# Reordering the transpose-and-multiply phase: the high/low split of each adjacency tile runs one tile earlier, and the next group's raw-tile work follows at a shorter distance

A Trainium2 kernel in raw Bass, reviewed for correctness before it was run.

## The reference

~~~python
import numpy as np
import jax
import jax.numpy as jnp
def _softmax(x, axis=-1):
    return jax.nn.softmax(x, axis=axis)
def _gelu(x):
    return jax.nn.gelu(x, approximate=True)
def _silu(x):
    return jax.nn.silu(x)
def _sigmoid(x):
    return jax.nn.sigmoid(x)
def _layernorm(x, axis=-1, eps=1e-05):
    m = jnp.mean(x, axis=axis, keepdims=True)
    v = jnp.var(x, axis=axis, keepdims=True)
    return (x - m) / jnp.sqrt(v + eps)
def _scatter_add(tgt, idx, src, axis=0):
    return tgt.at[idx].add(src)
def _segment_sum(src, seg, n):
    return jax.ops.segment_sum(src, seg, n)
kernel_name = 'mk_adj_preln_d4_adj_r2_98d958'
def setup_inputs(seed: int=0):
    np.random.seed(seed)
    _w = jnp.asarray
    def _rec_inputs():
        import jax
        import jax.numpy as jnp
        _gk = jax.random.key(seed)
        x = 0.0001732 + 1 * jax.random.normal(jax.random.fold_in(_gk, 1), (5120, 64), jnp.float32)
        _a = jax.random.bernoulli(jax.random.fold_in(_gk, 2), 0.0015625, (5120, 5120))
        _af = _a.astype(jnp.float32)
        _af = _af * jax.random.uniform(jax.random.fold_in(_gk, 3), (5120, 5120), jnp.float32, 0.05, 0.02)
        adj = _af
        return (x, adj)
    x, adj = _rec_inputs()
    def _L0_gnn_setup():
        import jax, jax.numpy as jnp
        import numpy as np
        N_USERS = 2048
        N_ITEMS = 3072
        EMB = 64
        LN_EPS = 1e-05
        key = jax.random.key(seed)
        ks = jax.random.split(key, 10)
        N = N_USERS + N_ITEMS
        ego = jax.random.normal(ks[0], (N, EMB), jnp.float32)
        adj = (jax.random.uniform(ks[1], (N, N), jnp.float32) < 0.01).astype(jnp.float32) * 0.02
        xav = float(np.sqrt(6.0 / (EMB + EMB)))
        W_u = jax.random.uniform(ks[2], (EMB, EMB), jnp.float32, -xav, xav)
        W_i = jax.random.uniform(ks[3], (EMB, EMB), jnp.float32, -xav, xav)
        diag_u = jax.random.uniform(ks[4], (N_USERS,), jnp.float32, 0.99, 1.01)
        diag_i = jax.random.uniform(ks[5], (N_ITEMS,), jnp.float32, 0.99, 1.01)
        par_u = jax.random.uniform(ks[6], (2,), jnp.float32, 0.0, 0.99)
        par_i = jax.random.uniform(ks[7], (2,), jnp.float32, 0.0, 0.99)
        ln_gamma = jnp.ones((EMB,), jnp.float32)
        ln_beta = jnp.zeros((EMB,), jnp.float32)
        return {'ego_embeddings': ego, 'adj': adj, 'W_u': W_u, 'diag_u': diag_u, 'par_u': par_u, 'W_i': W_i, 'diag_i': diag_i, 'par_i': par_i, 'ln_gamma': ln_gamma, 'ln_beta': ln_beta}
    _L0_gnn_all = _L0_gnn_setup()
    _L0_gnn_in = {k: v for k, v in _L0_gnn_all.items() if k in ('W_u', 'diag_u', 'par_u', 'W_i', 'diag_i', 'par_i', 'ln_gamma', 'ln_beta')}
    del _L0_gnn_all
    def _L1_gnn_setup():
        import jax, jax.numpy as jnp
        import numpy as np
        N = 8192
        D = 64
        key = jax.random.key(seed)
        kx, ka = jax.random.split(key)
        x = jax.random.normal(kx, (N, D), dtype=jnp.float32)
        adj = jax.random.uniform(ka, (N, N), dtype=jnp.float32)
        return {'x': x, 'adj': adj}
    _L1_gnn_all = _L1_gnn_setup()
    _L1_gnn_in = {k: v for k, v in _L1_gnn_all.items() if k in ()}
    del _L1_gnn_all
    def _L2_gnn_setup():
        import jax, jax.numpy as jnp
        import numpy as np
        N, F_IN, F_OUT, K = (8192, 64, 64, 3)
        key = jax.random.key(seed)
        k1, k2, k3, k4 = jax.random.split(key, 4)
        x = jax.random.normal(k1, (N, F_IN), dtype=jnp.float32)
        L_tilde = jax.random.normal(k2, (N, N), dtype=jnp.float32) / np.float32(np.sqrt(N))
        stdv = 1.0 / np.sqrt(F_OUT)
        weights = jax.random.uniform(k3, (K + 1, F_IN, F_OUT), dtype=jnp.float32, minval=-stdv, maxval=stdv)
        bias = jax.random.uniform(k4, (F_OUT,), dtype=jnp.float32, minval=-stdv, maxval=stdv)
        return {'x': x, 'L_tilde': L_tilde, 'weights': weights, 'bias': bias}
    _L2_gnn_all = _L2_gnn_setup()
    _L2_gnn_in = {k: v for k, v in _L2_gnn_all.items() if k in ('weights', 'bias')}
    del _L2_gnn_all
    def _L3_gnn_setup():
        import jax, jax.numpy as jnp
        import numpy as np
        N = 5000
        DIN = 64
        DOUT = 64
        key = jax.random.key(seed)
        kx, ka, kw = jax.random.split(key, 3)
        x = jax.random.normal(kx, (N, DIN), dtype=jnp.float32)
        u = jax.random.uniform(ka, (N, N), dtype=jnp.float32)
        adj = (u < 0.01).astype(jnp.float32)
        adj = jnp.maximum(adj, adj.T) * (1.0 - jnp.eye(N, dtype=jnp.float32))
        W = jax.random.normal(kw, (DIN, DOUT), dtype=jnp.float32) * (1.0 / np.sqrt(DIN))
        b = jnp.zeros((DOUT,), dtype=jnp.float32)
        return {'x': x, 'adj_matrix': adj, 'W': W, 'b': b}
    _L3_gnn_all = _L3_gnn_setup()
    _L3_gnn_in = {k: v for k, v in _L3_gnn_all.items() if k in ('W', 'b')}
    del _L3_gnn_all
    return {'x': x, 'adj': adj, 'L0_gnn_W_u': _L0_gnn_in['W_u'], 'L0_gnn_diag_u': _L0_gnn_in['diag_u'], 'L0_gnn_par_u': _L0_gnn_in['par_u'], 'L0_gnn_W_i': _L0_gnn_in['W_i'], 'L0_gnn_diag_i': _L0_gnn_in['diag_i'], 'L0_gnn_par_i': _L0_gnn_in['par_i'], 'L0_gnn_ln_gamma': _L0_gnn_in['ln_gamma'], 'L0_gnn_ln_beta': _L0_gnn_in['ln_beta'], 'L2_gnn_weights': _L2_gnn_in['weights'], 'L2_gnn_bias': _L2_gnn_in['bias'], 'L3_gnn_W': _L3_gnn_in['W'], 'L3_gnn_b': _L3_gnn_in['b']}
def reference(x, adj, L0_gnn_W_u, L0_gnn_diag_u, L0_gnn_par_u, L0_gnn_W_i, L0_gnn_diag_i, L0_gnn_par_i, L0_gnn_ln_gamma, L0_gnn_ln_beta, L2_gnn_weights, L2_gnn_bias, L3_gnn_W, L3_gnn_b):
    import jax
    import jax.numpy as jnp
    def _L0_gnn_ref(ego_embeddings, adj, W_u, diag_u, par_u, W_i, diag_i, par_i, ln_gamma, ln_beta):
        import jax, jax.numpy as jnp
        import numpy as np
        N_USERS = 2048
        N_ITEMS = 3072
        EMB = 64
        LN_EPS = 1e-05
        nu = diag_u.shape[0]
        res = ego_embeddings
        ego_u = ego_embeddings[:nu]
        ego_i = ego_embeddings[nu:]
        u = par_u[0] * par_u[1] * (diag_u[:, None] * ego_u @ W_u) + ego_u
        i = par_i[0] * par_i[1] * (diag_i[:, None] * ego_i @ W_i) + ego_i
        e = jnp.concatenate([u, i], axis=0)
        h = adj @ (adj.T @ e)
        mu = jnp.mean(h, axis=-1, keepdims=True)
        var = jnp.var(h, axis=-1, keepdims=True)
        out = (h - mu) * jax.lax.rsqrt(var + LN_EPS) * ln_gamma + ln_beta + res
        return out
    def _L1_gnn_ref(x, adj):
        import jax, jax.numpy as jnp
        import numpy as np
        N = 8192
        D = 64
        return jnp.matmul(adj, x)
    def _L2_gnn_ref(x, L_tilde, weights, bias):
        import jax, jax.numpy as jnp
        import numpy as np
        N, F_IN, F_OUT, K = (8192, 64, 64, 3)
        T_prev = x
        out = T_prev @ weights[0]
        T_curr = L_tilde @ x
        out = out + T_curr @ weights[1]
        for k in range(2, K + 1):
            T_next = 2.0 * (L_tilde @ T_curr) - T_prev
            out = out + T_next @ weights[k]
            T_prev, T_curr = (T_curr, T_next)
        return out + bias
    def _L3_gnn_ref(x, adj_matrix, W, b):
        import jax, jax.numpy as jnp
        import numpy as np
        N = 5000
        DIN = 64
        DOUT = 64
        n = adj_matrix.shape[0]
        a = adj_matrix + jnp.eye(n, dtype=adj_matrix.dtype)
        degree = jnp.sum(a, axis=1)
        d_is = jnp.power(degree, -0.5)
        d_is = jnp.where(jnp.isinf(d_is), 0.0, d_is)
        a_norm = d_is[:, None] * a * d_is[None, :]
        h = x @ W + b
        out = jnp.maximum(a_norm @ h, 0.0)
        return out
    h = jnp.maximum(_layernorm(x, axis=-1), 0.0)
    x = x + _L0_gnn_ref(h, adj, L0_gnn_W_u, L0_gnn_diag_u, L0_gnn_par_u, L0_gnn_W_i, L0_gnn_diag_i, L0_gnn_par_i, L0_gnn_ln_gamma, L0_gnn_ln_beta)
    h = jnp.maximum(_layernorm(x, axis=-1), 0.0)
    x = x + _L1_gnn_ref(h, adj)
    h = jnp.maximum(_layernorm(x, axis=-1), 0.0)
    x = x + _L2_gnn_ref(h, adj, L2_gnn_weights, L2_gnn_bias)
    h = jnp.maximum(_layernorm(x, axis=-1), 0.0)
    x = x + _L3_gnn_ref(h, adj, L3_gnn_W, L3_gnn_b)
    return x
_drawn_inputs = setup_inputs
def setup_inputs(seed=0):
    import zlib
    import numpy as np
    out = dict(_drawn_inputs(seed))
    spreads = {'L0_gnn_ln_gamma': (1.0, 0.2), 'L0_gnn_ln_beta': (0.0, 0.1), 'L3_gnn_b': (0.0, 0.292)}
    factors = {'L0_gnn_diag_u': 8.0, 'L0_gnn_diag_i': 8.0}
    for name, (base, spread) in spreads.items():
        noise = np.random.default_rng([zlib.crc32(name.encode()), seed]).standard_normal(out[name].shape)
        drawn = base * np.exp(spread * noise) if base else spread * noise
        out[name] = jnp.asarray(drawn.astype(out[name].dtype))
    for name, factor in factors.items():
        out[name] = (out[name] * factor).astype(out[name].dtype)
    return out
~~~

## The kernel before

This version passed the check below.

Parts that the change does not touch are left out, as marked.

~~~python
import concourse.bass as bass
from concourse import mybir
from contextlib import ExitStack
import numpy as np
F32 = mybir.dt.float32
F32R = mybir.dt.float32r
ALU = mybir.AluOpType
ACT = mybir.ActivationFunctionType
AX = mybir.AxisListType
P = 128
N = 5120
D = 64
U = 2048
B = 512
SUB = B // P
NB = N // B
NT = N // P
HALVES = 2
HS = SUB // HALVES
PASSES = 5
SLOTS = 4
LAG = 2
AHEAD = 3
OWN_BANKS = 3
EPS = 1e-5
RD = SUB * D
class Chain:
    def __init__(self, eng, sem):
        self.eng, self.sem, self.n = eng, sem, 0
    def step(self, ins):
        ins.then_inc(self.sem, 1)
        self.n += 1
        self.eng.wait_ge(self.sem, self.n)
WEIGH = [(5,), (3,), (3,), (3, 7), ()]
MAKE = [(4,), (), (2,), (2, 7, 9), ()]
SPLIT = [5, 3, 3, 10, None]
class Plan:
    def __init__(self):
        self.tiles = []
        self.step_tile = []
        self.rows = []
        self.ended = {}
        self.row_no = {}
        self.end_step = {}
        self.first_own, self.last_own, self.first_dual, self.last_dual = {}, {}, {}, {}
        self.dual_rows = []
        self.has_part = set()
        ready = {(0, m): 0 for m in range(NB)}
        turns = set()
        covered = {(0, m): set() for m in range(NB)}
        for p in range(PASSES):
            order = list(range(NB)) if p % 2 == 0 else list(range(NB))[::-1]
            cols = {m: [k for k in order if k not in covered[p, m]] for m in order}
            late = order[0] if p else None
            seq = []
            head = order[:OWN_BANKS] if p else []
            seq += [(m, k) for m in head for k in cols[m] if k != late]
            seq += [(m, k) for m in head for k in cols[m] if k == late]
            seq += [(m, k) for m in order if m not in head for k in cols[m]]
            left = {m: len(cols[m]) for m in order}
            for m in order:
                covered[p + 1, m] = set()
            for m, k in seq:
                while ready[p, k] > len(self.step_tile) or \
                        left[m] == 1 and turns & {len(self.step_tile) + d for d in WEIGH[p]}:
                    self.step_tile.append(None)
                step, n = len(self.step_tile), len(self.tiles)
                dual = p + 1 < PASSES and ready.get((p + 1, k), 1 << 30) <= step + LAG
                self.step_tile.append(n)
                self.tiles.append((p, m, k, dual))
                self.first_own.setdefault((p, m), n)
                self.last_own[p, m] = n
                if dual:
                    covered[p + 1, m].add(k)
                    if (p + 1, m) not in self.first_dual:
                        self.first_dual[p + 1, m] = n
                        self.dual_rows.append((p + 1, m))
                    self.last_dual[p + 1, m] = n
                left[m] -= 1
                if left[m] == 0:
                    turns |= {step + d for d in WEIGH[p]}
                    self.row_no[p, m] = len(self.rows)
                    self.end_step[p, m] = step
                    self.ended.setdefault(step, []).append(len(self.rows))
                    self.rows.append((p, m))
                    if SPLIT[p] is not None:
                        ready[p + 1, m] = step + SPLIT[p]
        self.tile_step = {n: s for s, n in enumerate(self.step_tile) if n is not None}
        self.steps = len(self.step_tile) + 6
        self.step_tile += [None] * 6
        turns = sorted((self.end_step[p, m] + d, self.row_no[p, m], j)
                       for (p, m) in self.rows for j, d in enumerate(WEIGH[p]))
        self.weigh_no = {(r, j): q for q, (_, r, j) in enumerate(turns)}
        self.own_no, self.dual_no, count = {}, {}, 0
        for s, n in enumerate(self.step_tile):
            if n is not None:
                count += 1
                self.own_no[n] = count
            n = self.step_tile[s - LAG] if s >= LAG else None
            if n is not None and self.tiles[n][3]:
                count += 1
                self.dual_no[n] = count
# ... lines 103 to 117 left out
def gnn_stack(nc, x_d, adj_d, wu_d, du_d, pu_d, wi_d, di_d, pi_d, gam_d, bet_d, w2_d, b2_d, w3_d, b3_d, out_d):
    plan = Plan()
    ctx = ExitStack()
    with ctx:
        def sb(name, shape, dt=F32, stack=ctx):
            return stack.enter_context(nc.sbuf_tensor(name, shape, dt))
        def sem(name):
            return ctx.enter_context(nc.semaphore(name))
        adj_t = nc.dram_tensor("adj_t", (NB, NB, P, SUB, B), F32, kind="Internal").ap()
        whole = [sb(f"whole{s}", [P, SUB, B]) for s in range(2)]
        high = [sb(f"high{s}", [P, SUB, B], F32R) for s in range(2)]
        low = [sb(f"low{s}", [P, SUB, B], F32R) for s in range(2)]
        X = sb("X", [P, NT, D])
        E = sb("E", [P, NT, D])
        R = sb("R", [P, NT, D])
# ... lines 133 to 149 left out
        with ExitStack() as early:
            raw = sb("raw", [P, NB, SUB, B], F32, early)
            h_acc = sb("h_acc", [P, NB, B], F32, early)
            S = sb("S", [P, NT, D], F32, early)
            ego_t = [sb(f"ego_t{i}", [D, B], F32, early) for i in range(2)]
            sq_early = [sb(f"sq_early{i}", [P, SUB, D], F32, early) for i in range(2)]
        whole += [sb(f"whole{s}", [P, SUB, B]) for s in range(2, SLOTS)]
        high += [sb(f"high{s}", [P, SUB, B], F32R) for s in range(2, SLOTS)]
        low += [sb(f"low{s}", [P, SUB, B], F32R) for s in range(2, SLOTS)]
        part = sb("part", [P, NB, B])
        y_sb = [sb(f"y_sb{i}", [P, B]) for i in range(2)]
# ... lines 161 to 166 left out
        turned = [ctx.enter_context(nc.psum_tensor(f"turned{h}", [P, HS, B], F32)) for h in range(HALVES)]
        acc = [ctx.enter_context(nc.psum_tensor(f"acc{i}", [P, B], F32)) for i in range(2)]
        aux = [ctx.enter_context(nc.psum_tensor(f"aux{i}", [P, B], F32)) for i in range(2)]
# ... lines 170 to 181 left out
        half_copied = sem("half_copied")
        high_ready = sem("high_ready")
        low_ready = sem("low_ready")
        used = sem("used")
        deg_summed = sem("deg_summed")
        h_added = sem("h_added")
        t_done = sem("t_done")
        t_high = sem("t_high")
# ... lines 190 to 224 left out
        WEIGHTS = [(w2[:, 0, :],), (w2[:, 1, :],), (w2[:, 2, :],), (w2[:, 3, :], w3[:, :]), ()]
        SOURCE = [(E,), (R,), (E,), (R, R), ()]
        MADE = [E, R, E, E]
        LN_START = [("start", m) for m in range(NB)]
        LN_H = [x for i in range(NB + 2) for x in ((("h", i),) if i < NB else ()) + ((("x", i - 2),) if i >= 2 else ())]
        LN_PASS = [(p, m) for p, m in plan.rows if p in (0, 3)]
        LN_NO = {x: i for i, x in enumerate(LN_START + LN_H + LN_PASS)}
# ... lines 232 to 240 left out
        N_STEPS = plan.steps
        DUAL_NO = {row: i for i, row in enumerate(plan.dual_rows)}
        TOTAL_TILES = NB * NB
        block = ctx.enter_context(nc.Block())
        @block.sync
        def _(sp):
# ... lines 247 to 249 left out
            def store(g, m):
                sp.wait_ge(half_copied, g * (NB * 2) + (2 * m + 2))
                src = whole[m % 2][:, :, :].rearrange("p a n -> p (a n)")
                dst = adj_t_v[:, m, g] if isinstance(g, int) else \
                    adj_t_v[:, m, bass.ds(g, 1), :].rearrange("p g n -> p (g n)")
                sp.dma_start(dst, src).then_inc(stored[m % 2], 16)
            def load_next(g, m):
                sp.wait_ge(deg_summed, g * NB + (m + 1))
                src = adj_v[:, m, :, g + 1, :] if isinstance(g, int) else \
                    adj_v[:, m, :, bass.ds(g + 1, 1), :].rearrange("p a g k -> p a (g k)")
                sp.dma_start(raw[:, m], src).then_inc(raw_in[m], 16)
# ... lines 261 to 271 left out
            for n, (p, m, k, dual) in enumerate(plan.tiles):
                if n >= SLOTS:
                    sp.wait_ge(low_ready, TOTAL_TILES + n - SLOTS + 1)
                elif n < 2:
                    sp.wait_ge(low_ready, TOTAL_TILES)
                sp.dma_start(whole[n % SLOTS][:, :, :].rearrange("p a n -> p (a n)"), adj_t_v[:, m, k]) \
                    .then_inc(whole_in[n % SLOTS], 16)
        @block.tensor
        def _(pe):
            def multiply(v, slot, bank, start, stop):
                for i in range(SUB):
                    for piece in (high, low):
                        last = nc.tensor.matmul(bank, v[:, i, :], piece[slot][:, i, :],
                                                start=start and i == 0 and piece is high,
                                                stop=stop and i == SUB - 1 and piece is low)
                return last
            pe.wait_ge(made, 3)
            for m in range(NB + 1):
# ... lines 290 to 296 left out
                if m >= 1:
# ... lines 298 to 303 left out
                    for a in range(SUB):
                        last = nc.tensor.matmul(aux[1][:, a * D:(a + 1) * D], ego_t[r % 2][:, a * P:(a + 1) * P],
                                                w_in[:, 0 if r * B < U else 1, :], start=True, stop=True)
                    last.then_inc(ego_mult, 1)
            def turn(g, m):
                for h in range(HALVES):
                    if not (isinstance(g, int) and g * NB + m == 0):
                        pe.wait_ge(half_copied, g * (NB * 2) + (2 * m + h - 1))
                    for b in range(HS):
# ... lines 313 to 317 left out
            def products_for_t(g, m):
                pe.wait_ge(raw_in[m], g * 16 + 16)
                for a in range(SUB):
                    for b in range(SUB):
                        last = nc.tensor.matmul(aux[0][:, b * D:(b + 1) * D], raw[:, m, a, b * P:(b + 1) * P],
                                                E[:, m * SUB + a, :], start=(m == 0 and a == 0 and b == 0),
                                                stop=(m == NB - 1 and a == SUB - 1), skip_group_check=True)
                if m == NB - 1:
                    last.then_inc(t_done, 1)
            def group(g, followed=True):
                first = isinstance(g, int) and g == 0
                for m in range(NB):
                    if m + 1 < NB:
                        turn(g, m + 1)
                    if m == 0:
                        pe.wait_ge(t_ready, g + 1)
                    pe.wait_ge(low_ready, g * NB + (m + 1))
                    if not (first and m < 2):
                        pe.wait_ge(h_added, g * NB + (m - 1))
                    multiply(t_cur, m % 2, acc[m % 2][:, :], True, True).then_inc(used, 1)
                    if followed and m >= AHEAD:
                        products_for_t(g + 1, m - AHEAD)
                if followed:
                    turn(g, NB)
                    for m in range(NB - AHEAD, NB):
                        products_for_t(g + 1, m)
            pe.wait_ge(ego_copied, NB)
# ... lines 345 to 349 left out
            with pe.Fori(1, NB - 1) as g:
                group(g)
            group(NB - 1, followed=False)
            pe.wait_ge(h_added, TOTAL_TILES)
            for m in range(NB):
                if m >= 2:
# ... lines 356 to 361 left out
            def aux_read(pe, r):
# ... lines 363 to 367 left out
                elif p in (2, 3):
                    pe.wait_ge(rows_ready, features_made(r, 0))
                else:
                    pe.wait_ge(y_read, r - 3 * NB + 1)
            for s in range(N_STEPS):
                n = plan.step_tile[s]
                if n is not None:
                    p, m, k, dual = plan.tiles[n]
                    pe.wait_ge(low_ready, TOTAL_TILES + n + 1)
                    pe.wait_ge(feats_ready, k + 1 if p == 0 else NB + plan.row_no[p - 1, k] + 1)
                    first, last_one = plan.first_own[p, m] == n, plan.last_own[p, m] == n
                    number = NB * p + (m if p % 2 == 0 else NB - 1 - m)
                    if first and number >= OWN_BANKS:
                        pe.wait_ge(y_saved, number - OWN_BANKS + 1)
                    multiply(feats[p % 2][:, of(k)], n % SLOTS, own_bank[number % OWN_BANKS], first, last_one) \
# ... lines 383 to 389 left out
                                                fold[:, :], start=True, stop=True)
                    last.then_inc(y_rows, 1)
                for r, j in plan.turns_at(s):
                    q, (p, m) = plan.weigh_no[r, j], plan.rows[r]
                    if p == 1:
                        pe.wait_ge(y_copied, r - NB + 1)
                    else:
                        pe.wait_ge(rows_ready, features_made(r, j))
                    if q >= 1:
                        pe.wait_ge(feat_copied, q)
                    for a in range(SUB):
                        last = nc.tensor.transpose(aux[1][0:D, a * P:(a + 1) * P], SOURCE[p][j][:, m * SUB + a, :], ident[:, :])
                    last.then_inc(feat_turned, 1)
                for r, j in plan.turns_at(s, 1):
                    q, (p, m) = plan.weigh_no[r, j], plan.rows[r]
                    pe.wait_ge(feat_copied, q + 1)
                    if q >= 1:
                        pe.wait_ge(mult_read, q)
                    for a in range(SUB):
                        last = nc.tensor.matmul(weighed[:, a, :], feat_t[q % 2][:, a * P:(a + 1) * P], WEIGHTS[p][j],
                                                start=True, stop=True)
                    last.then_inc(feat_mult, 1)
                n = plan.step_tile[s - LAG] if s >= LAG else None
                if n is not None and plan.tiles[n][3]:
                    p, m, k, _ = plan.tiles[n]
                    row = (p + 1, m)
                    i = DUAL_NO[row]
                    pe.wait_ge(feats_ready, NB + plan.row_no[p, k] + 1)
                    first, last_one = plan.first_dual[row] == n, plan.last_dual[row] == n
                    if first and i >= 2:
                        pe.wait_ge(part_saved, i - 1)
                    multiply(feats[(p + 1) % 2][:, of(k)], n % SLOTS, dual_bank[i % 2], first, last_one) \
                        .then_inc(multiplied, 1)
        @block.scalar
        def _(act):
            chain = Chain(act, act_step)
            for dst, src in ((w_in[:, 0, :], wu_d), (w_in[:, 1, :], wi_d), (w3[:, :], w3_d),
                             (w2[:, :, :], w2_d.rearrange("k i o -> i k o"))):
                act.dma_start(dst, src).then_inc(weights_in, 16)
            for dst, src in ((diag[:, 0:U // P], du_d.rearrange("(t p) -> p t", p=P)),
                             (diag[:, U // P:NT], di_d.rearrange("(t p) -> p t", p=P)),
                             (par[:, 0:2], pu_d.partition_broadcast(P)), (par[:, 2:4], pi_d.partition_broadcast(P)),
                             (gam[:, :], gam_d.partition_broadcast(P)), (bet[:, :], bet_d.partition_broadcast(P)),
                             (b2[:, :], b2_d.partition_broadcast(P)), (b3[:, :], b3_d.partition_broadcast(P))):
                act.dma_start(dst, src, allow_slow_non_contiguous=True).then_inc(vectors_in, 16)
            def square(row, v, out):
                act.wait_ge(centred, LN_NO[row] + 1)
                nc.scalar.activation(out, v, ACT.Square).then_inc(squared, 1)
            def copy_ego(m):
                act.wait_ge(ego_turned, m + 1)
                if m >= 2:
                    act.wait_ge(ego_mult, m - 1)
                nc.scalar.activation(ego_t[m % 2][:, :], aux[0][0:D, :], ACT.Copy).then_inc(ego_copied, 1)
            for m in range(NB + 2):
                if m < NB:
                    square(("start", m), R[:, of(m), :], sq_early[m % 2][:, :, :])
                if m >= 2:
                    copy_ego(m - 2)
            def copy_turned(g, m):
                for h in range(HALVES):
                    act.wait_ge(half_turned, g * (NB * 2) + (2 * m + h + 1))
                    if h == 0 and not (isinstance(g, int) and g * NB + m < 2):
                        act.wait_ge(stored[m % 2], g * (16 * NB // 2) + 16 * (m // 2))
                        act.wait_ge(low_ready, g * NB + (m - 1))
                    nc.scalar.activation(whole[m % 2][:, h * HS:(h + 1) * HS, :], turned[h][:, :, :],
                                         ACT.Copy).then_inc(half_copied, 1)
            def take_high(g, m):
                act.wait_ge(half_copied, g * (NB * 2) + (2 * m + 2))
                if not (isinstance(g, int) and g * NB + m < 2):
                    act.wait_ge(used, g * NB + (m - 1))
                nc.scalar.activation(high[m % 2][:, :, :], whole[m % 2][:, :, :], ACT.Copy).then_inc(high_ready, 1)
            def take_t_high(g):
                act.wait_ge(t_done, g + 1)
                if not isinstance(g, int) or g > 0:
                    act.wait_ge(used, g * NB)
                nc.scalar.activation(t_cur[:, :, 0:D], aux_rows[0], ACT.Copy).then_inc(t_high, 1)
            def group(g, followed=True):
                for m in range(NB):
                    take_high(g, m)
                    if m + 1 < NB or followed:
                        copy_turned(g, m + 1)
                if followed:
                    take_t_high(g + 1)
            copy_turned(0, 0)
            take_t_high(0)
            group(0)
            with act.Fori(1, NB - 1) as g:
                group(g)
            group(NB - 1, followed=False)
            for i in range(NB + 5):
                if i < NB:
                    square(("h", i), E[:, of(i), :], sq[i % 2][:, :, :])
                if 0 <= i - 2 < NB:
                    square(("x", i - 2), E[:, of(i - 2), :], cen[i % 2][:, :, :])
                if 0 <= i - 4 < NB:
                    act.wait_ge(rows_ready, i - 4 + 1)
                    nc.scalar.activation(feats[0][:, of(i - 4), 0:D], R[:, of(i - 4), :], ACT.Copy).then_inc(upper_ready, 1)
            for s in range(N_STEPS):
                n = plan.step_tile[s]
                if n is not None:
                    slot = n % SLOTS
                    act.wait_ge(whole_in[slot], 16 * (n // SLOTS + 1))
                    if n >= SLOTS:
                        act.wait_ge(multiplied, plan.used_no(n - SLOTS))
                    nc.scalar.activation(high[slot][:, :, :], whole[slot][:, :, :], ACT.Copy).then_inc(high_ready, 1)
                for i in plan.part_saved_in.get(s, []):
                    p, m = plan.dual_rows[i]
                    act.wait_ge(multiplied, plan.dual_no[plan.last_dual[p, m]])
                    act.wait_ge(y_saved, plan.row_no[p - 1, m] + 1)
                    nc.scalar.activation(part[:, m, :], dual_bank[i % 2], ACT.Copy).then_inc(part_saved, 1)
                for r in plan.rows_at(s, 3, 1):
                    p, m = plan.rows[r]
                    act.wait_ge(y_rows, r + 1)
                    nc.scalar.activation(R[:, of(m), :], aux_rows[0], ACT.Copy).then_inc(y_copied, 1)
                    nc.scalar.activation(feats[0][:, of(m), 0:D], aux_rows[0], ACT.Copy).then_inc(upper_ready, 1)
                for r in plan.rows_at(s, 3, 0) + plan.rows_at(s, 6, 3):
                    square(plan.rows[r], cen[r % 2][:, :, :], sq[r % 2][:, :, :])
                for r in plan.rows_at(s, 5, 0) + plan.rows_at(s, 3, 2) + plan.rows_at(s, 10, 3):
                    p, m = plan.rows[r]
                    act.wait_ge(rows_ready, features_made(r, len(MAKE[p]) - 1))
                    nc.scalar.activation(feats[(p + 1) % 2][:, of(m), 0:D], MADE[p][:, of(m), :], ACT.Copy).then_inc(upper_ready, 1)
                for r, j in plan.turns_at(s, 2):
                    q = plan.weigh_no[r, j]
                    act.wait_ge(feat_turned, q + 1)
                    if q >= 2:
                        act.wait_ge(feat_mult, q - 1)
                    nc.scalar.activation(feat_t[q % 2][:, :], aux[1][0:D, :], ACT.Copy).then_inc(feat_copied, 1)
                for r in plan.rows_at(s, 4, 4):
                    p, m = plan.rows[r]
                    i = r - 4 * NB
                    act.wait_ge(out_ready, i + 1)
                    act.dma_start(out_v[:, m], out_rows[i % 2][:, :, :]).then_inc(out_stored[i % 2], 16)
            for i in range(2):
                act.wait_ge(out_stored[i], 16 * NB // 2)
        @block.vector
        def _(dve):
            chain = Chain(dve, dve_step)
            stt = nc.vector.scalar_tensor_tensor
            def centre(row, v, m, out):
                chain.step(nc.vector.tensor_reduce(total[:, of(m)], v, AX.X, ALU.add))
                stt(out, over_features(total[:, of(m)]), -1.0 / D, v, ALU.mult, ALU.add).then_inc(centred, 1)
            def variance(row, squares, m):
                dve.wait_ge(squared, LN_NO[row] + 1)
                chain.step(nc.vector.tensor_reduce(rstd[:, of(m)], squares, AX.X, ALU.add))
                nc.vector.tensor_scalar(rstd[:, of(m)], rstd[:, of(m)], 1.0 / D, EPS, ALU.mult, ALU.add).then_inc(var_ready, 1)
            def relu_norm(row, c, m, out):
                dve.wait_ge(pow_ready, LN_NO[row] + 1)
                return stt(out, c, 0.0, over_features(rstd[:, of(m)]), ALU.max, ALU.mult)
            dve.wait_ge(x_in, 16)
            for i in range(NB + 4):
                if i < NB:
                    centre(("start", i), X[:, of(i), :], i, R[:, of(i), :])
                if 0 <= i - 1 < NB:
                    variance(("start", i - 1), sq_early[(i - 1) % 2][:, :, :], i - 1)
                if 0 <= i - 2 < NB:
                    m = i - 2
                    chain.step(relu_norm(("start", m), R[:, of(m), :], m, R[:, of(m), :]))
                    if m == 0:
                        dve.wait_ge(vectors_in, 16 * 8)
                        chain.step(nc.vector.tensor_tensor(par[:, 0:1], par[:, 0:1], par[:, 1:2], ALU.mult))
                        chain.step(nc.vector.tensor_tensor(par[:, 2:3], par[:, 2:3], par[:, 3:4], ALU.mult))
                    nc.vector.tensor_tensor(S[:, of(m), :], R[:, of(m), :], over_features(diag[:, of(m)]),
                                            ALU.mult).then_inc(ego_ready, 1)
                if 0 <= i - 4 < NB:
                    m = i - 4
                    dve.wait_ge(ego_mult, m + 1)
                    stt(E[:, of(m), :], aux_rows[1], par[:, 0:1] if m * B < U else par[:, 2:3], R[:, of(m), :],
                        ALU.mult, ALU.add).then_inc(e_ready, 1)
            def sum_rows(g, m):
                dve.wait_ge(raw_in[m], g * 16 + 16)
                out = deg_part[:, of(m), g] if isinstance(g, int) else \
                    deg_part[:, of(m), bass.ds(g, 1)].rearrange("p a g -> p (a g)")
                nc.vector.tensor_reduce(out, raw[:, m], AX.X, ALU.add).then_inc(deg_summed, 1)
            def take_t_rest(g):
                dve.wait_ge(t_high, g + 1)
                nc.vector.tensor_tensor(t_cur[:, :, D:2 * D], aux_rows[0], t_cur[:, :, 0:D].bitcast(F32),
                                        ALU.subtract).then_inc(t_ready, 1)
            def add_h(g, m):
                dve.wait_ge(used, g * NB + (m + 1))
                if isinstance(g, int) and g == 0:
                    ins = nc.vector.tensor_copy(h_acc[:, m, :], acc[m % 2][:, :])
                else:
                    ins = nc.vector.tensor_tensor(h_acc[:, m, :], acc[m % 2][:, :], h_acc[:, m, :], ALU.add)
                ins.then_inc(h_added, 1)
            def group(g, followed=True):
                for m in range(NB):
                    dve.wait_ge(high_ready, g * NB + (m + 1))
                    nc.vector.tensor_tensor(low[m % 2][:, :, :], whole[m % 2][:, :, :],
                                            high[m % 2][:, :, :].bitcast(F32), ALU.subtract).then_inc(low_ready, 1)
                    if m >= 1:
                        if m == 1 and not (isinstance(g, int) and g == 0):
                            dve.wait_ge(h_added, g * NB)
                        add_h(g, m - 1)
                    if followed and m >= AHEAD:
                        sum_rows(g + 1, m - AHEAD)
                add_h(g, NB - 1)
                if followed:
                    for m in range(NB - AHEAD, NB):
                        if m == NB - 1:
                            take_t_rest(g + 1)
                        sum_rows(g + 1, m)
            for m in range(NB):
                sum_rows(0, m)
            take_t_rest(0)
            group(0)
            with dve.Fori(1, NB - 1) as g:
                group(g)
            group(NB - 1, followed=False)
            dve.wait_ge(deg_summed, TOTAL_TILES)
            nc.vector.tensor_reduce(dis[:, :], deg_part[:, :, :], AX.X, ALU.add).then_inc(deg_ready, 1)
            for i in range(NB + 5):
                if i < NB:
                    dve.wait_ge(h_rows, i + 1)
                    chain.step(nc.vector.tensor_reduce(total[:, of(i)], aux_rows[i % 2], AX.X, ALU.add))
                    stt(E[:, of(i), :], over_features(total[:, of(i)]), -1.0 / D, aux_rows[i % 2],
                        ALU.mult, ALU.add).then_inc(centred, 1)
                if 0 <= i - 1 < NB:
                    variance(("h", i - 1), sq[(i - 1) % 2][:, :, :], i - 1)
                if 0 <= i - 2 < NB:
                    m = i - 2
                    dve.wait_ge(pow_ready, LN_NO["h", m] + 1)
                    e, x = E[:, of(m), :], X[:, of(m), :]
                    chain.step(nc.vector.tensor_tensor(e, e, over_features(rstd[:, of(m)]), ALU.mult))
                    chain.step(nc.vector.tensor_tensor(e, e, over_nodes(gam), ALU.mult))
                    chain.step(nc.vector.tensor_tensor(e, e, over_nodes(bet), ALU.add))
                    chain.step(nc.vector.tensor_tensor(e, e, R[:, of(m), :], ALU.add))
                    chain.step(nc.vector.tensor_tensor(x, x, e, ALU.add))
                    centre(("x", m), x, m, e)
                if 0 <= i - 3 < NB:
                    variance(("x", i - 3), cen[(i - 3) % 2][:, :, :], i - 3)
                if 0 <= i - 4 < NB:
                    m = i - 4
                    relu_norm(("x", m), E[:, of(m), :], m, R[:, of(m), :]).then_inc(rows_ready, 1)
                if 0 <= i - 5 < NB:
                    m = i - 5
                    dve.wait_ge(upper_ready, m + 1)
                    nc.vector.tensor_tensor(feats[0][:, of(m), D:2 * D], R[:, of(m), :],
                                            feats[0][:, of(m), 0:D].bitcast(F32), ALU.subtract).then_inc(feats_ready, 1)
            def take_rest(r):
                p, m = plan.rows[r]
                dve.wait_ge(upper_ready, NB + r + 1)
                nc.vector.tensor_tensor(feats[(p + 1) % 2][:, of(m), D:2 * D], MADE[p][:, of(m), :],
                                        feats[(p + 1) % 2][:, of(m), 0:D].bitcast(F32), ALU.subtract).then_inc(feats_ready, 1)
            for s in range(N_STEPS):
                n = plan.step_tile[s]
                if n is not None:
                    slot = n % SLOTS
                    dve.wait_ge(high_ready, TOTAL_TILES + n + 1)
                    nc.vector.tensor_tensor(low[slot][:, :, :], whole[slot][:, :, :], high[slot][:, :, :].bitcast(F32),
                                            ALU.subtract).then_inc(low_ready, 1)
                for r in plan.rows_at(s, 10, 3):
                    take_rest(r)
                for r in plan.rows_at(s, 9, 3):
                    p, m = plan.rows[r]
                    dve.wait_ge(feat_mult, plan.weigh_no[r, 1] + 1)
                    g = E[:, of(m), :]
                    nc.vector.tensor_tensor(g, weighed, over_nodes(b3), ALU.add).then_inc(mult_read, 1)
                    dve.wait_ge(mult_read, plan.weigh_no[r, 1] + 1)
                    dve.wait_ge(dis_ready, 1)
                    nc.vector.tensor_tensor(g, g, over_features(dis[:, of(m)]), ALU.mult).then_inc(rows_ready, 1)
                for r in plan.rows_at(s, 7, 3):
                    p, m = plan.rows[r]
                    relu_norm((p, m), cen[r % 2][:, :, :], m, R[:, of(m), :]).then_inc(rows_ready, 1)
                for r in plan.rows_at(s, 6, 3):
                    variance(plan.rows[r], sq[r % 2][:, :, :], plan.rows[r][1])
                for r, j in plan.turns_at(s, 2):
                    p, m = plan.rows[r]
                    if j == 0:
                        q = plan.weigh_no[r, j]
                        dve.wait_ge(feat_mult, q + 1)
                        nc.vector.tensor_tensor(X[:, of(m), :], weighed, X[:, of(m), :], ALU.add).then_inc(mult_read, 1)
                        dve.wait_ge(mult_read, q + 1)
                        if p == 3:
                            centre((p, m), X[:, of(m), :], m, cen[r % 2][:, :, :])
                for r in plan.rows_at(s, 5, 0):
                    take_rest(r)
                for r in plan.rows_at(s, 4, 0):
                    p, m = plan.rows[r]
                    relu_norm((p, m), cen[r % 2][:, :, :], m, E[:, of(m), :]).then_inc(rows_ready, 1)
                    chain.step(nc.vector.tensor_tensor(X[:, of(m), :], X[:, of(m), :], over_nodes(b2), ALU.add))
                for r in plan.rows_at(s, 3, 0):
                    variance(plan.rows[r], sq[r % 2][:, :, :], plan.rows[r][1])
                for r in plan.rows_at(s, 3, 1):
                    m = plan.rows[r][1]
                    dve.wait_ge(upper_ready, NB + r + 1)
                    nc.vector.tensor_tensor(feats[0][:, of(m), D:2 * D], aux_rows[0],
                                            feats[0][:, of(m), 0:D].bitcast(F32), ALU.subtract).then_inc(feats_ready, 1)
                for r in plan.rows_at(s, 3, 2):
                    take_rest(r)
                for r in plan.rows_at(s, 2, *range(PASSES)):
# ... lines 680 to 688 left out
                    elif p in (2, 3):
                        v = E if p == 2 else R
                        stt(v[:, of(m), :], aux_rows[0], 2.0, v[:, of(m), :], ALU.mult, ALU.subtract).then_inc(rows_ready, 1)
                    else:
                        i = r - 4 * NB
                        o = cen[r % 2][:, :, :]
# ... lines 695 to 700 left out
                for r in plan.rows_at(s, 1, *range(PASSES)):
# ... lines 702 to 705 left out
                    if (p, m) in DUAL_NO:
                        dve.wait_ge(part_saved, DUAL_NO[p, m] + 1)
                        ins = nc.vector.tensor_tensor(y_sb[r % 2][:, :], own_bank[r % OWN_BANKS], part[:, m, :], ALU.add)
                    else:
                        ins = nc.vector.tensor_copy(y_sb[r % 2][:, :], own_bank[r % OWN_BANKS])
                    ins.then_inc(y_saved, 1)
# ... lines 712 to 740 left out
_INS = ['x', 'adj', 'L0_gnn_W_u', 'L0_gnn_diag_u', 'L0_gnn_par_u', 'L0_gnn_W_i', 'L0_gnn_diag_i', 'L0_gnn_par_i',
        'L0_gnn_ln_gamma', 'L0_gnn_ln_beta', 'L2_gnn_weights', 'L2_gnn_bias', 'L3_gnn_W', 'L3_gnn_b']
def kernel(**inputs):
# ... lines 744 to 749 left out
    for name in _INS:
        a = _np.ascontiguousarray(inputs[name])
        arrays[f"in_{name}_dram"] = a
        args.append(nc.dram_tensor(f"in_{name}_dram", a.shape, _mybir.dt.from_np(a.dtype), kind="ExternalInput").ap())
    out = nc.dram_tensor("out_dram", (N, D), _mybir.dt.float32, kind="ExternalOutput").ap()
# ... lines 755 to 758 left out
~~~

## The change

In the ten-by-ten phase that forms `adj @ (adj.T @ e)`, the ACT and DVE streams are shifted so that the next tile's high and low parts are ready before the current tile's product is collected, across group boundaries as well. ACT pairs `copy_turned` with `take_high` on the same tile, and DVE runs `take_low(g, m + 1)` ahead of `add_h(g, m)`. `take_t_rest` moves in front of the last `add_h`, so the next group's first product can start sooner. `AHEAD` drops from 3 to 1, spreading the next group's row sums and products for t more evenly over the current group.

~~~diff
--- before.py
+++ after.py
@@ -19,9 +19,9 @@
 HS = SUB // HALVES
 PASSES = 5
 SLOTS = 4
 LAG = 2
-AHEAD = 3
+AHEAD = 1
 OWN_BANKS = 3
 EPS = 1e-5
 RD = SUB * D
 class Chain:
@@ -463,15 +463,15 @@
                 if not isinstance(g, int) or g > 0:
                     act.wait_ge(used, g * NB)
                 nc.scalar.activation(t_cur[:, :, 0:D], aux_rows[0], ACT.Copy).then_inc(t_high, 1)
             def group(g, followed=True):
-                for m in range(NB):
+                for m in range(1, NB + 1 if followed else NB):
+                    copy_turned(g, m)
                     take_high(g, m)
-                    if m + 1 < NB or followed:
-                        copy_turned(g, m + 1)
                 if followed:
                     take_t_high(g + 1)
             copy_turned(0, 0)
+            take_high(0, 0)
             take_t_high(0)
             group(0)
             with act.Fori(1, NB - 1) as g:
                 group(g)
@@ -563,8 +563,12 @@
             def take_t_rest(g):
                 dve.wait_ge(t_high, g + 1)
                 nc.vector.tensor_tensor(t_cur[:, :, D:2 * D], aux_rows[0], t_cur[:, :, 0:D].bitcast(F32),
                                         ALU.subtract).then_inc(t_ready, 1)
+            def take_low(g, m):
+                dve.wait_ge(high_ready, g * NB + (m + 1))
+                nc.vector.tensor_tensor(low[m % 2][:, :, :], whole[m % 2][:, :, :],
+                                        high[m % 2][:, :, :].bitcast(F32), ALU.subtract).then_inc(low_ready, 1)
             def add_h(g, m):
                 dve.wait_ge(used, g * NB + (m + 1))
                 if isinstance(g, int) and g == 0:
                     ins = nc.vector.tensor_copy(h_acc[:, m, :], acc[m % 2][:, :])
@@ -572,25 +576,23 @@
                     ins = nc.vector.tensor_tensor(h_acc[:, m, :], acc[m % 2][:, :], h_acc[:, m, :], ALU.add)
                 ins.then_inc(h_added, 1)
             def group(g, followed=True):
                 for m in range(NB):
-                    dve.wait_ge(high_ready, g * NB + (m + 1))
-                    nc.vector.tensor_tensor(low[m % 2][:, :, :], whole[m % 2][:, :, :],
-                                            high[m % 2][:, :, :].bitcast(F32), ALU.subtract).then_inc(low_ready, 1)
-                    if m >= 1:
-                        if m == 1 and not (isinstance(g, int) and g == 0):
-                            dve.wait_ge(h_added, g * NB)
-                        add_h(g, m - 1)
+                    if m + 1 < NB or followed:
+                        take_low(g, m + 1)
+                    if m == 0 and not (isinstance(g, int) and g == 0):
+                        dve.wait_ge(h_added, g * NB)
+                    if m == NB - 1 and followed:
+                        take_t_rest(g + 1)
+                    add_h(g, m)
                     if followed and m >= AHEAD:
                         sum_rows(g + 1, m - AHEAD)
-                add_h(g, NB - 1)
                 if followed:
                     for m in range(NB - AHEAD, NB):
-                        if m == NB - 1:
-                            take_t_rest(g + 1)
                         sum_rows(g + 1, m)
             for m in range(NB):
                 sum_rows(0, m)
+            take_low(0, 0)
             take_t_rest(0)
             group(0)
             with dve.Fori(1, NB - 1) as g:
                 group(g)
~~~

## The check

The check is the build for the chip, then a run in the instruction-level simulator with its race detector on. The run must end, and the outputs must be finite and agree with the reference within bounds. The ways it can end:

A. it passes
B. a data race: two accesses to the same memory (SBUF, PSUM or DRAM) that nothing orders, a PSUM bank conflict among them
C. a semaphore race: a wait that different increments can meet, or an increment or clear that is not ordered with a wait and can change what the wait sees
D. deadlock or hang: instructions wait on each other for ever, whether the build finds the cycle, the simulator stops, or the run times out
E. NaN or inf turns up in an output or on the way
F. wrong values: finite, but they differ from the reference by more than the check allows
G. a read of memory that was never written or still holds another tile's data, or an access out of bounds
H. the build refuses the kernel: no space, an operand or instruction that the hardware rules do not allow, or a check of the builder such as low-precision accumulation
I. the chip stops the program with an error

## The review, before the run

Notation: block (g, m), with (g, 10) equal to (g+1, 0).

**Counts.** `range(1, NB + 1 if followed else NB)` parses as 1..10, or 1..9 in the last group. `high_ready` gets 1 + 9·10 + 9 = 100 increments. `low_ready` gets `take_low(0, 0)`, ten in each followed group and nine in the last, also 100. The later waits on `TOTAL_TILES` therefore keep their meaning. `deg_summed` and the products for t still run in order 0..9: m = 1..9 give 0..8, and the tail gives 9.

**ACT order.** Apart from the start, the only move is `take_high(g+1, 0)` ahead of `take_t_high(g+1)`. As `take_high(g, 10)` it waits for `half_copied` 20g+22, which is its own copy, and `used` 10g+9, which is multiply (g, 8), the last reader of `high[0]`. Both are correct.

**DVE order, group end.** This place deserves the least trust: `take_low(g, 10)`, `take_t_rest(g+1)`, `add_h(g, 9)`.
- `take_low(g, 10)` needs the PE to reach `turn(g, NB)`, past multiply (g, 9) and `products_for_t(g+1, 8)`.
- Multiply (g, 9) needs `low_ready` 10g+10, given at m = 8, and `h_added` 10g+8, which is `add_h(g, 7)`. Both come earlier on DVE.
- `copy_turned(g, 10)` needs `stored[0]` at 80g+80, the store of (g, 8), and `low_ready` 10g+9. Both are met.
- `take_t_rest(g+1)` needs `t_done`, hence `products_for_t(g+1, 9)`, hence `load_next(g, 9)`. That load waits for `deg_summed` 10g+10, given at the end of the previous group.

None of these needs `add_h(g, 9)`, so there is no cycle.

**AHEAD = 1.** At step m, PE and DVE both wait for the reload of `raw[m-1]`. SP needs `half_copied` of (g, m-1) and a row sum from the previous group. Below m = 9 PE has already issued `turn(g, m+1)`, so even an SP order one or two tiles late would not block there. The SP loop is not shown, but nothing in the change touches it. The shorter distance costs only waiting time.

**Reuse of `raw`.** PE runs `products_for_t(g, m)` before `turn(g, m)` for every m, including m = 0. The `half_copied` wait in `store`, with the `deg_summed` wait in `load_next`, therefore still covers all readers.

**`whole`, `high`, `low`.** `copy_turned` waits for the store and for `low_ready` of the block two earlier. `low[m % 2]` is rewritten only after `high_ready`, which follows `used` of block m-2.

**`t_cur` and `aux[0]`.** `take_t_high(g+1)` waits for `used` 10g+10, so group g has finished with `t_cur`. The next products now start at m = 1, after PE's `t_ready` wait at m = 0, so ACT and DVE have finished reading the bank. The Trainium skill's PSUM page says a `first_mm` matmul clears the whole bank's bits on the 32-partition quadrants it writes. Only one start is issued per t, and other work uses other banks.

**`acc`.** Multiply (g+1, 0) may now run before `add_h(g, 9)`, but they use banks 0 and 1. It waits for `h_added` 10g+9, which is `add_h(g, 8)`. Multiply (g+1, 1) waits for 10g+10.

**`h_acc`.** `dve.wait_ge(h_added, g * NB)` now sits at m = 0, before `add_h(g, 0)`, so the read-modify-write is still ordered against the previous group.

**Start.** `take_low(0, 0)` needs only `copy_turned(0, 0)` and `take_high(0, 0)`, which do not depend on `take_t_rest(0)`.

**Last group and aliasing.** `take_low(9, 9)` is still followed by `add_h(9, 8)` and `add_h(9, 9)`, as before. The row sums of group 9 finish before `take_low(9, 1)`, so the tiles that reuse the early memory gain no new exposure.

**Numerics and build.** Operands, summation order and allocations are unchanged. Symbolic waits keep the form g times a constant plus a constant.

Chances: A 92%, B 2.5%, C 1%, D 3%, E 0.3%, F 0.5%, G 0.3%, H 0.3%, I 0.1%.

Forecast: A

## The result

The version passed the check.

## Which parts matter

Each of these was run through the same check:

- the change without its part at lines 23 to 23 (from `AHEAD = 3`) of the kernel before: passed the check
- the change without its part at lines 576 to 589 (from `dve.wait_ge(high_ready, g * NB + (m + 1))`) of the kernel before: failed with a data race ("RaceCondition: Single-core race (core 0) / WRITE(low0) without proper synchronization with prior op WRITE(low0) which is DVE instruction #83, but this WRITE is only synchronized with DVE instructions through #72. / Prior Instruction I-10417 : DVE TensorTensor wait:S[high_ready]>=1 out=[dt.float32r@low0_set:[[2048, 128], [1, 2048]]] in=[dt.float32@whole0_set:[[2048, 128], [1, 2048]], dt.float32@high0_set:[[2048, 128], [1, 2048]]] op=AluOpType.subtract  update:S[low_ready]++1")

## Why

The change shifts the split by one block. Number block (g, m) as b = 10g + m. Each place that the shift touches keeps its order through a count.

**Each block is split once.** DVE now does `take_low(0, 0)` before `group(0)`, and the loop does `take_low(g, m + 1)`. That is 1 + 9·10 + 9 = 100 subtractions, in block order. ACT likewise gives 1 + 9·10 + 9 = 100 increments of `high_ready`. So PE's `pe.wait_ge(low_ready, g * NB + (m + 1))` still names the right block, and the later waits built on `TOTAL_TILES` keep their meaning.

The run without lines 576 to 589 shows what holds this together. It keeps the new `take_low(0, 0)` beside the old loop body, so block 0 is split twice. Counting DVE instructions without waits, the start loop has 7 for each of ten rows plus two for `par`, 72 in all. `sum_rows(0, m)` makes ten more, and `take_low(0, 0)` is number 83. The message names "DVE instruction #83", with the wait `S[high_ready]>=1`. The second write is not printed. The count points to the old loop's first trip, which waits for the same value 1 and so does not wait for number 83. "Only synchronized with DVE instructions through #72" is the end of the start loop.

**Reuse of `low`.** In the full change the second and later writes of a buffer are ordered. `take_low` for block b waits for `high_ready` b + 1. That `take_high` waits for `used` b - 1, the multiply of block b - 2, which waited for `low_ready` b - 1. So the earlier write and the PE read are both finished. The index 10 at a group's end falls on buffer 0, as block (g+1, 0) does, because NB is even.

**`whole`.** `copy_turned` still waits on `stored[m % 2]` and on `low_ready` of block b - 2. For m = 10 the first wait is 80g + 80, the fifth store of the even buffer in that group.

**`t_cur` and `aux[0]`.** `take_t_high(g+1)` waits for `used` 10g + 10, so group g's products have finished with `t_cur`. DVE waits on `t_high` before it reads the bank. PE starts the following t at m = 1 of group g+1, after `pe.wait_ge(t_ready, g + 1)` of that group at m = 0. Moving `take_t_rest` ahead of `add_h(g, 9)` uses none of that addition's result.

**No cycle at the group's end.** DVE stands at `take_low(g, 10)`, then `take_t_rest(g+1)`, then `add_h(g, 9)`. PE reaches `turn(g, NB)` after multiply (g, 9), which needs `low_ready` 10g + 10, given in DVE's trip m = 8, and `h_added` 10g + 8, given by `add_h(g, 7)`. Both lie earlier in DVE's code. `t_done` needs the reload of `raw[9]`, which waits for `deg_summed` 10g + 10, reached before group g's loop starts.

**`acc`.** Multiply (g+1, 0) may run before `add_h(g, 9)`, but it writes bank `acc[0]` while the addition reads `acc[1]`. Its own wait, `h_added` 10g + 9, covers `add_h(g, 8)`, the last reader of `acc[0]`.

**`AHEAD`.** The run that keeps `AHEAD = 3` also passes, so the smaller distance is not needed for correctness. With 1, DVE and PE wait sooner for reloads, and the passing run shows that the SP order allows it.

**Small slips, not run.** Without `take_low(0, 0)`, the wait `low_ready` >= 1 would be met by block 1's split, and PE would read `low[0]` unwritten. Stopping the ACT loop at NB in followed groups would leave out the copy and the high part of block (g, 10); PE's `turn(g + 1, 1)` would then wait for `half_copied` 20g + 21 and ACT's next copy for that `turn`, so the phase would stop.

**Not settled.** No run left out the ACT part, and none left out the early `take_t_rest` alone. The SP loop of this phase is left out of the listing, so its order cannot be read; the pass shows that it served this version. No timing is shown.

## On a chip

The pass does not say whether the new order is faster on a chip, and no timing is shown. The Trainium skill's page "PSUM — Partial Sum Buffer" says that two engines on one bank and quadrant at once raise an error and can corrupt data; the code keeps `acc` and `aux[0]` apart in this phase by semaphore waits, so for those banks the order rests on the waits and not on engine speeds.

## The review in hindsight

The forecast was right. The step that decided it was the count: "`low_ready` gets `take_low(0, 0)`, ten in each followed group and nine in the last, also 100", together with the chain "`low[m % 2]` is rewritten only after `high_ready`, which follows `used` of block m-2". The run with the old loop body breaks those two: block 0 is split twice, and no wait between the two writes covers the first.

One step is right, and more can be said about its line. The review says that the wait `h_added` at m = 0 is there "so the read-modify-write is still ordered against the previous group". By count, `add_h(g, m)` waits for `used` 10g + m + 1, and multiply (g, m) already waited for `h_added` 10g + m - 1. That covers the previous group's addition to the same row, ten places back. The wait is sound, but it is not the only thing that orders the two. The conclusion does not change.

## What to carry to other kernels

When a loop is shifted one step ahead, the step before the loop and the loop body form one change: count the increments over the prologue, every trip and the last group, and check that each buffer is written once per block. Two instructions on one engine that wait for the same semaphore value are not ordered with each other by that wait; by the count, the run with the old body failed on such a pair of writes. For each buffer that is used again, follow the waits from the new write back through the reader to the old write.
